# A change to a kernel

A Trainium2 kernel in raw Bass. Each change is traced through the code before it is run; then its result is given, and at the end why.

## The inputs

From the reference program:

~~~python
kernel_name = 'mk_recurrent_d1_jaxref_r2_4894c2'
_drawn_inputs = setup_inputs
def setup_inputs(seed: int=0):
    np.random.seed(seed)
    _w = jnp.asarray
    def _L0_attn_setup():
        import jax, jax.numpy as jnp
        import numpy as np
        LN_EPS = 1e-05
        key = jax.random.key(seed)
        ks = jax.random.split(key, 5)
        B, S, E, H = (4, 512, 512, 16)
        sd = E ** (-0.5)
        return {'x': jax.random.normal(ks[0], (B, S, E), jnp.float32), 'Wq': jax.random.normal(ks[1], (E, E), jnp.float32) * sd, 'Wk': jax.random.normal(ks[2], (E, E), jnp.float32) * sd, 'Wv': jax.random.normal(ks[3], (E, E), jnp.float32) * sd, 'bias_table': jax.random.normal(ks[4], (2 * S - 1, H), jnp.float32) * 0.02, 'ln_gamma': jnp.ones((E,), jnp.float32), 'ln_beta': jnp.zeros((E,), jnp.float32)}
    _L0_attn_in = _L0_attn_setup()
    def _L0_ffn_setup():
        import jax, jax.numpy as jnp
        import numpy as np
        import math
        BETA = 0.9
        THRESHOLD = 1.0
        NUM_STEPS = 5
        ALPHA = 2.0
        @jax.custom_vjp
        def spike_fn(u):
            return (u > 0).astype(u.dtype)
        def _spike_fwd(u):
            return (spike_fn(u), u)
        def _spike_bwd(u, g):
            s = jnp.pi / 2.0 * ALPHA * u
            return (g * (ALPHA / 2.0) / (1.0 + s * s),)
        spike_fn.defvjp(_spike_fwd, _spike_bwd)
        key = jax.random.key(seed)
        k1, k2, k3 = jax.random.split(key, 3)
        n_embd = 512
        x = jax.random.normal(k1, (4, 1024, n_embd), dtype=jnp.float32)
        W_fc = jax.random.normal(k2, (4 * n_embd, n_embd), dtype=jnp.float32) / math.sqrt(n_embd)
        W_proj = jax.random.normal(k3, (n_embd, 4 * n_embd), dtype=jnp.float32) / math.sqrt(4 * n_embd)
        return {'x': x, 'W_fc': W_fc, 'W_proj': W_proj}
    _L0_ffn_in = _L0_ffn_setup()
    _d = {'L0_attn_x': _L0_attn_in['x'], 'L0_attn_Wq': _L0_attn_in['Wq'], 'L0_attn_Wk': _L0_attn_in['Wk'], 'L0_attn_Wv': _L0_attn_in['Wv'], 'L0_attn_bias_table': _L0_attn_in['bias_table'], 'L0_attn_ln_gamma': _L0_attn_in['ln_gamma'], 'L0_attn_ln_beta': _L0_attn_in['ln_beta'], 'L0_ffn_W_fc': _L0_ffn_in['W_fc'], 'L0_ffn_W_proj': _L0_ffn_in['W_proj']}
    _x0 = _d['L0_attn_x']
    _d['L0_attn_x'] = jax.random.normal(jax.random.fold_in(jax.random.key(seed), 1), (8, 1024, 512), dtype=_x0.dtype)
    del _x0
    return _d
def setup_inputs(seed=0):
    import zlib
    import numpy as np
    out = dict(_drawn_inputs(seed))
    spreads = {'L0_attn_ln_gamma': (1.0, 0.2), 'L0_attn_ln_beta': (0.0, 0.1)}
    factors = {'L0_attn_Wq': 6.036, 'L0_attn_Wk': 5.863}
    for name, (base, spread) in spreads.items():
        noise = np.random.default_rng([zlib.crc32(name.encode()), seed]).standard_normal(out[name].shape)
        drawn = base * np.exp(spread * noise) if base else spread * noise
        out[name] = jnp.asarray(drawn.astype(out[name].dtype))
    for name, factor in factors.items():
        out[name] = (out[name] * factor).astype(out[name].dtype)
    return out
~~~

## The kernel

This version passes the check below. Parts that the changes do not touch are left out, as marked.

~~~python
import math
from contextlib import ExitStack
import numpy as np
import concourse.bass as bass
from concourse import mybir
ALU = mybir.AluOpType
ACT = mybir.ActivationFunctionType
F32 = mybir.dt.float32
F16 = mybir.dt.float16
BF16 = mybir.dt.bfloat16
I32 = mybir.dt.int32
AX = mybir.AxisListType.X
P = 128
BANK = 512
# ... lines 15 to 19 left out
EB = 4
FB = 16
# ... lines 22 to 45 left out
def wait(eng, s, value):
    if not (isinstance(value, int) and value <= 0):
        eng.wait_ge(s, value)
class SpikingGate:
    def __init__(self, nc, ctx, d):
        self.nc, self.d = nc, d
        sem = lambda name: ctx.enter_context(nc.semaphore(name))
        sb = lambda name, shape: ctx.enter_context(nc.sbuf_tensor(name, shape, F32))
# ... lines 54 to 73 left out
        self.multiplied = sem("multiplied")
        self.last_counted = sem("last_counted")
        self.gate_stored = sem("gate_stored")
    def load_base(self, eng, c):
        wait(eng, self.gate_stored, c * 32)
        eng.dma_start(self.base[:], self.d["x"].rearrange("(c t p) e -> c p t e", p=P, t=4)[c]).then_inc(self.base_loaded, 16)
    def multiply(self, c, t):
        pool, gate, product, done = self.nc.gpsimd, self.gate[:, t, :], self.product[:, t, :], (c * 4 + t) * 3
        if t == 0:
            pool.wait_ge(self.norm_loaded, 32)
            pool.wait_ge(self.base_loaded, c * 16 + 16)
        pool.wait_ge(self.gated, c * 4 + t + 1)
        self.nc.gpsimd.tensor_tensor(product, gate, self.beta, ALU.mult).then_inc(self.multiplied, 1)
        pool.wait_ge(self.multiplied, done + 1)
        self.nc.gpsimd.tensor_tensor(self.base[:, t, :], self.base[:, t, :], product, ALU.add).then_inc(self.multiplied, 1)
        pool.wait_ge(self.multiplied, done + 2)
        self.nc.gpsimd.tensor_tensor(gate, gate, self.gamma, ALU.mult).then_inc(self.multiplied, 1)
        pool.wait_ge(self.multiplied, done + 3)
    def last_step(self, n, gate):
        pool, NC = self.nc.gpsimd, self.d["x"].shape[0] // 512
        if n < 36:
# ... lines 95 to 98 left out
            if adds:
                self.nc.gpsimd.tensor_tensor(gate[:, t, :], gate[:, t, :], spare, ALU.add).then_inc(self.last_counted, 1)
# ... lines 101 to 104 left out
        else:
# ... lines 106 to 114 left out
            op.then_inc(self.multiplied, 1)
            pool.wait_ge(self.multiplied, (NC - 1) * 12 + n - 35)
    def store(self, eng, c, gate=None):
        eng.wait_ge(self.multiplied, c * 12 + 12)
        for name, tiles in (("gate", self.gate if gate is None else gate), ("base", self.base[:])):
            eng.dma_start(self.d[name].rearrange("(c t p) e -> c p t e", p=P, t=4)[c], tiles).then_inc(self.gate_stored, 16)
    def count_spikes(self, c, t, i):
        dve, y, spikes = self.nc.vector, self.y[:, t, :], self.spikes[:, t, :]
        if i == 0:
            dve.wait_ge(self.y_ready, c * 4 + t + 1)
            wait(dve, self.multiplied, c * 12)
# ... lines 126 to 151 left out
HG = 4
S = 1024
# ... lines 154 to 156 left out
TW = S
TABLE_COLS = S - 1 + P
# ... lines 159 to 173 stand in the diff
        self.nc = nc
        sem = lambda name: ctx.enter_context(nc.semaphore(name))
        shared = ctx.enter_context(nc.sbuf_tensor("x_or_queries", [P, 3, 4, 512], F32))
        half = lambda i: shared[:, i].rearrange("p a n -> p (a n)").bitcast(F16)
        self.x_in, self.xn = shared[:, 0], shared[:, 1]
        self.xn_part = half(2).rearrange("p (a t n) -> p a t n", a=2, t=4)
        self.turns = shared[:, 0].rearrange("p a n -> p (a n)").rearrange("p (j t n) -> p j t n", j=4, t=2)
        self.turn_part = half(1).rearrange("p (a j t n) -> p a j t n", a=2, j=4, t=2)
        self.nat = half(0).rearrange("p (w a s) -> p w a s", w=2, a=2)
        self.qst = half(1).rearrange("p (j s) -> p j s", j=HG)
        self.kst = half(2).rearrange("p (j s) -> p j s", j=HG)
        self.ones_set = sem("first_ones_set")
# ... lines 186 to 211 left out
    def subtracted(self, pool, G, par, half):
        n, sub, step = G * 2 + half, self.sub, self.sub_step
        base = n * 6
        pool.wait_ge(self.ln_done, n + 1)
        wait(pool, self.rows_ps, n - 1)
        wait(pool, step, base)
        columns = lambda r: self.subT[:, half, :, :, r].rearrange("p q j -> p j q")
        self.nc.gpsimd.tensor_tensor(sub[:, 0], self.nmax[:, par, :, half * 4:half * 4 + 4], self.lnd[:, half],
                                     ALU.subtract).then_inc(step, 1)
        for r in range(2):
            pool.wait_ge(step, base + 2 * r + 1)
            self.nc.gpsimd.tensor_tensor(columns(r), sub[:, r], self.unit[:], ALU.mult).then_inc(step, 1)
            pool.wait_ge(step, base + 2 * r + 2)
            self.nc.gpsimd.tensor_tensor(sub[:, r + 1], sub[:, r], columns(r), ALU.subtract).then_inc(step, 1)
        pool.wait_ge(step, base + 5)
        self.nc.gpsimd.tensor_tensor(columns(2), sub[:, 2], self.unit[:], ALU.mult).then_inc(step, 1)
# ... lines 228 to 240 left out
    def load_rows(self, sp, qst, G, half):
        sp.wait_ge(self.rows_read, G * 2 + half + 1)
        for j in range(HG):
            sp.dma_start(qst[ROWS:ROWS + SUBTRACTED, j, half * 512:(half + 1) * 512],
                         self.sub_rows[j * HD:j * HD + SUBTRACTED, half, :]).then_inc(self.rows_loaded[half], 16)
    def stack(self, sp, nat, qst, kst):
        for j in range(HG):
            rows = slice(j * HD, (j + 1) * HD)
            for dst, at, src, part in ((qst, 0, 0, 0), (kst, 0, 1, 0), (qst, 1, 0, 0),
                                       (kst, 1, 1, 1), (qst, 2, 0, 1), (kst, 2, 1, 0)):
                sp.dma_start(dst[at * HD:(at + 1) * HD, j, :], nat[rows, src, part, :]).then_inc(self.stacked[j], 16)
PAIRS = FB // 2
HALF = 256
RINGW = 3
PRODUCTS = 7
# ... lines 256 to 262 stand in the diff
        pt = lambda name, shape, dt: ctx.enter_context(nc.psum_tensor(name, shape, dt))
        sem = lambda name: ctx.enter_context(nc.semaphore(name))
        ident = w["ident"]
        y_ready = spiking.y_ready
        x_in, xn, xn_part = first.x_in, first.xn, first.xn_part
        turns = first.turns
        turn_part = first.turn_part
        xnT = sb("xnT_part", [P, 2, 2, EB, 512], F16)
        other = spiking.recurrence_or_probs[:, 0].rearrange("p a n -> p (a n)").bitcast(F16)
        xnS = [sb("xnS_part", [P, 2, 4, 2, HALF], F16),
# ... lines 273 to 294 left out
        ones_set = sem("ones_set")
# ... lines 296 to 321 left out
        xn_ready = sem("xn_ready")
        turns_made = sem("turns_made")
# ... lines 324 to 326 left out
        xs_ps = sem("xs_ps")
        xs_hi = sem("xs_hi")
        xs_lo = sem("xs_lo")
        xn_hi = sem("xn_hi")
# ... lines 331 to 337 stand in the diff
        snapped = sem("snapped")
        combined = sem("combined")
# ... lines 340 to 346 left out
        tokens = spiking.gate_or_tokens
        raw_fc = [spiking.recurrence_or_probs[:, q] for q in range(4)]
        raw_pr = [tokens[:, 4 * k:4 * k + 4] for k in range(3)] + [spiking.x_or_gate[:]]
# ... lines 350 to 363 left out
        def made_into(p, m, part):
            if m == 0:
                return w["fc"][:, p % RINGW, 0:2, part]
            if m == 1:
                return w["fc"][:, p % RINGW, FROM_A22, part]
            return w["fc"][:, p % RINGW, 2 * m - 2:2 * m, part]
# ... lines 370 to 372 left out
        def square_of(n):
# ... lines 374 to 376 left out
                return flat(w["pr"][:, 1, 4 * (n - 4):4 * (n - 4) + 4, :]).bitcast(BF16)
# ... lines 378 to 383 stand in the diff
            elif f < 3:
                wait(eng, proj_done, (c - 1) * (FB - 1) + f + FB - 3)
            else:
                wait(eng, y_ps, c * 4)
        @block.sync
        def _(sp):
            def load_x(c):
                if c == 1:
                    sp.wait_ge(xs_ps, 4)
                sp.dma_start(x_in[:], d["x"].rearrange("(c t p) e -> c p t e", p=P, t=4)[c]).then_inc(x_loaded, 16)
# ... lines 394 to 405 stand in the diff
                if c == 0:
# ... lines 407 to 413 stand in the diff
                if c == 0:
                    load_x(1)
# ... lines 416 to 418 left out
                if c == 1:
                    sp.wait_ge(fc_lo, PAIRS * 4)
                    for dst, name in ((spiking.gamma, "gamma"), (spiking.beta, "beta")):
                        sp.dma_start(dst, bass.AP(tensor=d[name].tensor, offset=0, ap=[[0, P], [1, 512]])).then_inc(norm_loaded, 16)
                    sp.wait_ge(pr_lo, FB)
                if c >= 1:
                    spiking.load_base(sp, c - 1)
# ... lines 426 to 428 left out
                if c == 4:
                    sp.wait_ge(w_lo, 12)
                    sp.wait_ge(xt_stored, 64)
                    for half in range(2):
# ... lines 433 to 438 stand in the diff
                    sp.wait_ge(pr_lo, 8)
# ... lines 440 to 442 left out
                    sp.wait_ge(fc_lo, PAIRS * 4)
# ... lines 444 to 451 stand in the diff
                if c == NC - 1:
                    first.load_rows(sp, first.qst, 0, 0)
            norm_loaded = spiking.norm_loaded
            heads = d["table_ext"].shape[0] // NC
            load_x(0)
# ... lines 457 to 467 left out
        def _(pool):
            def sum_quarters(p):
# ... lines 470 to 474 left out
                nc.gpsimd.tensor_tensor(s1, a21, a22, ALU.add).then_inc(fc_summed, 1)
                pool.wait_ge(fc_summed, p * 4 + 1)
                nc.gpsimd.tensor_tensor(s2, s1, a11, ALU.subtract).then_inc(fc_summed, 1)
                nc.gpsimd.tensor_tensor(s3, a11, a21, ALU.subtract).then_inc(fc_summed, 1)
                pool.wait_ge(fc_summed, p * 4 + 3)
                nc.gpsimd.tensor_tensor(s4, a12, s2, ALU.subtract).then_inc(fc_summed, 1)
            def make_turns(c):
                b11, b21, b12, b22 = (xn[:, 2 * s:2 * s + 2, k * HALF:(k + 1) * HALF] for s in range(2) for k in range(2))
                pool.wait_ge(xn_ready, c * 4 + 4)
                nc.gpsimd.tensor_tensor(turns[:, TURN_3], b22, b12, ALU.subtract).then_inc(turns_made, 1)
                pool.wait_ge(turns_made, c * 4 + 1)
                nc.gpsimd.tensor_tensor(turns[:, TURN_2], turns[:, TURN_3], b11, ALU.add).then_inc(turns_made, 1)
# ... lines 487 to 492 stand in the diff
                                    base=0, pattern=[[-1, P]], channel_multiplier=1).then_inc(ident_step, 1)
# ... lines 494 to 498 left out
            make_turns(0)
            for p in range(1, 5):
                sum_quarters(p)
# ... lines 502 to 518 stand in the diff
            def take_bank(i):
                if last_read[i]:
                    pe.wait_ge(*last_read[i])
            def turn_quarter(c, j):
                take_bank(j % 2)
                pe.wait_ge(turn_hi, (c - 1) * 4 + j + 1)
                pe.wait_ge(turn_lo, (c - 1) * 4 + j + 1)
                for part in range(2):
                    for k in range(2):
                        for t in range(2):
                            at = part * BANK + k * HALF + t * P
                            last = nc.tensor.transpose(turned_bank(j)[:, at:at + P], turn_part[:, part, j, t, k * P:(k + 1) * P],
                                                       w["identh"][:])
                last.then_inc(xs_ps, 1)
                last_read[j % 2] = (xs_copied, (c - 1) * 8 + j * 2 + 2)
            def column_sums(n):
# ... lines 535 to 546 left out
                for c in range(4):
                    part = square_of(n)[:, c * BANK:(c + 1) * BANK]
# ... lines 549 to 555 left out
            def transpose(k):
                if k == 0:
                    pe.wait_ge(ident_step, 3)
                    pe.wait_ge(xn_ready, 4)
# ... lines 560 to 562 left out
            def transpose_turn(j):
                pe.wait_ge(turns_made, j + 1)
                pe.wait_ge(fc_largest, j + 1)
                for k in range(2):
                    for t in range(2):
                        at = k * HALF + t * P
                        last = nc.tensor.transpose(ps_y[:, j, at:at + P], turns[:, j, t, k * P:(k + 1) * P], ident[:])
                last.then_inc(xs_ps, 1)
            def product(n, i):
                c, p = n // PAIRS, n % PAIRS
                par = c % 2
                if i == 0:
                    if n < PAIRS:
# ... lines 576 to 578 left out
                        pe.wait_ge(fc_loaded[s], (n // RINGW + 1 - made_in(s)) * 16)
                    if n == 0:
# ... lines 581 to 587 stand in the diff
                elif i == 2:
# ... lines 589 to 596 stand in the diff
                elif i == 4:
                    pe.wait_ge(snapped, n * 4 + 2)
                elif i == 5:
# ... lines 600 to 605 stand in the diff
                    for a, b in TERMS:
                        if i in (0, 1, 5):
                            moving = xnT[:, par, b, k if i == 0 else k + 2, HALF if i == 5 else 0:512 if i == 5 else HALF]
                        else:
                            moving = xnS[par][:, b, {2: TURN_2, 3: TURN_3, 4: TURN_1, 6: TURN_4}[i], k, :]
# ... lines 611 to 613 left out
                last.then_inc(multiplied, 1)
# ... lines 615 to 700 left out
            pe.wait_ge(ones_set, 1)
# ... lines 702 to 718 left out
        def _(act):
# ... lines 720 to 734 left out
            def quarters_hi(p, m):
                if m == 0:
                    act.wait_ge(scale_step[FC], STEPS_OF[FC])
                    if p >= RINGW:
                        act.wait_ge(multiplied, (p - RINGW + 1) * PRODUCTS)
# ... lines 740 to 742 left out
                nc.scalar.activation(made_into(p, m, 0), made_from(p, m), ACT.Copy, scale=work[:, SCALE_FC:SCALE_FC + 1]).then_inc(fc_hi, 1)
# ... lines 744 to 746 left out
            def load_quarters(n):
# ... lines 748 to 752 left out
                act.wait_ge(multiplied, (n - RINGW + 1) * PRODUCTS)
# ... lines 754 to 759 left out
            def qkv_hi(m, k):
# ... lines 761 to 763 left out
                nc.scalar.activation(w["qkv"[m]][:, 0, k, :], raw_qkv[m][:, k, :], ACT.Copy, scale=work[:, c:c + 1]).then_inc(w_hi, 1)
            def root(c):
                act.wait_ge(stat_ready, c * 9 + 9)
                nc.scalar.activation(rs[:, 1, :], rs[:, 0, :], ACT.Ln).then_inc(var_logged, 1)
                act.wait_ge(var_logged, c + 1)
                nc.scalar.activation(rs[:, 2, :], rs[:, 1, :], ACT.Exp, scale=-0.5).then_inc(rstd_guess, 1)
            def first_hi(k):
                act.wait_ge(xt_ps, k + 1)
                nc.scalar.activation(xnT[:, 0, 0, k, :], first_bank(k), ACT.Copy).then_inc(xt_hi, 1)
            def first_turn_hi(j):
                act.wait_ge(xs_ps, j + 1)
                nc.scalar.activation(xnS[0][:, 0, j].rearrange("p k s -> p (k s)"), ps_y[:, j, :], ACT.Copy).then_inc(xs_hi, 1)
# ... lines 776 to 788 stand in the diff
                    if c == 1:
                        act.wait_ge(fc_lo, 8)
                act.wait_ge(xs_ps, c * 4 + j + 1)
                for part in range(2):
                    nc.scalar.activation(xnS[c % 2][:, part, j].rearrange("p k s -> p (k s)"),
                                         turned_bank(j)[:, part * BANK:(part + 1) * BANK], ACT.Copy).then_inc(xs_copied, 1)
            def fetch_x(c):
                act.wait_ge(turn_lo, (c - 1) * 4)
                nc.scalar.dma_start(x_in[:], d["x"].rearrange("(c t p) e -> c p t e", p=P, t=4)[c]).then_inc(x_loaded, 16)
            def first_qk_hi(q):
# ... lines 799 to 805 stand in the diff
                i = (n - LAST + PAIRS - 2) * 4 + s
                if not 0 <= i < FIRST_TILES:
# ... lines 808 to 814 left out
            def hid_hi(nf):
# ... lines 816 to 820 left out
                nc.scalar.activation(hid_part[:, f % 4, 0, :], hid[:, f % 2, :], ACT.Copy).then_inc(hi_done, 1)
            def snapshot(n, i):
                act.wait_ge(multiplied, n * PRODUCTS + (1, 3, 5)[i])
                if n:
                    act.wait_ge(combined, (n - 1) * 3 + (1, 3, 2)[i])
                nc.scalar.activation(snap[:, i, :], sum_a, ACT.Copy).then_inc(snapped, 1)
            def take_sum(n):
                act.wait_ge(multiplied, n * PRODUCTS + 6)
                wait(act, sq_done, 2 * n - 1)
                nc.scalar.activation(u12, sum_a, ACT.Copy).then_inc(snapped, 1)
            def copy_y(c, t):
                into = spiking.last_y if c == NC - 1 else y
                if t == 0:
                    if c == NC - 1:
                        act.wait_ge(spiking.gate_stored, (NC - 1) * 32)
                    else:
                        wait(act, spiking.counted, c * 20)
                    if c == 0:
                        act.wait_ge(fc_lo, PAIRS * 4)
                act.wait_ge(y_ps, c * 4 + t + 1)
# ... lines 841 to 861 stand in the diff
                    square_part(*SQUARE_AT[n])
                    square_part(SQUARE_AT[n][0], SQUARE_AT[n][1] + 1)
                if n in QKV_AT:
                    qkv_hi(QKV_AT[n], 0)
                if n == 2 * PAIRS + 3:
                    root_scale(QKV, 2, (0.5, 0.25))
            def after_second(n):
                c, p = n // PAIRS, n % PAIRS
                if n < PAIRS - 1:
                    quarters_hi(n + 1, 0)
                    quarters_hi(n + 1, 1)
# ... lines 873 to 882 stand in the diff
                    copy_turned(TURN_AT[n][0], TURN_AT[n][1])
                    if TURN_AT[n][1] and TURN_AT[n][0] < NC - 1:
                        fetch_x(TURN_AT[n][0] + 1)
                if n in QKV_AT:
                    qkv_hi(QKV_AT[n], 1)
            def after_third(n):
                c, p = n // PAIRS, n % PAIRS
                if n < PAIRS - 1:
                    quarters_hi(n + 1, 2)
# ... lines 892 to 901 stand in the diff
                    qkv_hi(QKV_AT[n], 2)
            def after_fourth(n):
                c, p = n // PAIRS, n % PAIRS
                if n == 0:
# ... lines 906 to 913 stand in the diff
                if n in SQUARE_AT:
# ... lines 915 to 920 left out
            def step(n):
                snapshot(n, 0)
                if PAIRS <= n + RINGW - 1 <= LAST:
# ... lines 924 to 968 left out
        def _(dve):
# ... lines 970 to 985 left out
            def quarters_lo(p, m):
                dve.wait_ge(fc_hi, p * 4 + m + 1)
                nc.vector.scalar_tensor_tensor(made_into(p, m, 1), made_from(p, m), work[:, SCALE_FC:SCALE_FC + 1], made_into(p, m, 0),
                                               ALU.mult, ALU.subtract).then_inc(fc_lo, 1)
            def projection_lo(f):
                dve.wait_ge(pr_hi, f + 1)
                nc.vector.scalar_tensor_tensor(w["pr"][:, 1, f, :], raw_pr[f // 4][:, f % 4, :], work[:, SCALE_PR:SCALE_PR + 1],
                                               w["pr"][:, 0, f, :], ALU.mult, ALU.subtract).then_inc(pr_lo, 1)
            def qkv_lo(m, k):
                c = SCALE_Q + m
                dve.wait_ge(w_hi, m * 4 + k + 1)
                nc.vector.scalar_tensor_tensor(w["qkv"[m]][:, 1, k, :], raw_qkv[m][:, k, :], work[:, c:c + 1], w["qkv"[m]][:, 0, k, :],
                                               ALU.mult, ALU.subtract).then_inc(w_lo, 1)
# ... lines 999 to 1032 left out
            def statistics(c, t):
                if t == 0:
                    dve.wait_ge(x_loaded, c * 16 + 16)
                wait(dve, stat_ready, (c - 1) * 9 + t + 5)
                nc.vector.bn_stats(stats[:, t, :], x_in[:, t, :]).then_inc(stat_ready, 1)
            def variances(c):
                wait(dve, xn_ready, c * 4)
                dve.wait_ge(stat_ready, c * 9 + 4)
                nc.vector.memset(rs[:, 7, :], 0.0)
                for t in range(4):
                    nc.vector.bn_aggr(mv[:, t, :], stats[:, t, :]).then_inc(stat_ready, 1)
                dve.wait_ge(stat_ready, c * 9 + 8)
                wait(dve, newton, c * 4)
                nc.vector.tensor_scalar(rs[:, 0, :], mv[:, :, 1], LN_EPS, None, ALU.add).then_inc(stat_ready, 1)
            def refine(c):
                dve.wait_ge(rstd_guess, c + 1)
                nc.vector.tensor_tensor(rs[:, 3, :], rs[:, 2, :], rs[:, 2, :], ALU.mult).then_inc(newton, 1)
                dve.wait_ge(newton, c * 4 + 1)
                nc.vector.tensor_tensor(rs[:, 4, :], rs[:, 3, :], rs[:, 0, :], ALU.mult).then_inc(newton, 1)
                dve.wait_ge(newton, c * 4 + 2)
                nc.vector.tensor_scalar(rs[:, 5, :], rs[:, 4, :], -0.5, 1.5, ALU.mult, ALU.add).then_inc(newton, 1)
                dve.wait_ge(newton, c * 4 + 3)
                nc.vector.tensor_tensor(rs[:, 6, :], rs[:, 5, :], rs[:, 2, :], ALU.mult).then_inc(newton, 1)
            def normalise(c, t):
                if t == 0:
                    dve.wait_ge(newton, c * 4 + 4)
# ... lines 1059 to 1065 stand in the diff
                dve.wait_ge(xt_hi, k + 1)
                nc.vector.tensor_tensor(xnT[:, 0, 1, k, :], first_bank(k), xnT[:, 0, 0, k, :], ALU.subtract).then_inc(xt_lo, 1)
            def first_turn_lo(j, n):
                dve.wait_ge(xs_hi, n + 1)
                nc.vector.tensor_tensor(xnS[0][:, 1, j].rearrange("p k s -> p (k s)"), ps_y[:, j, :],
                                        xnS[0][:, 0, j].rearrange("p k s -> p (k s)"), ALU.subtract).then_inc(xs_lo, 1)
# ... lines 1072 to 1082 stand in the diff
                nc.vector.scalar_tensor_tensor(first.nat[:, which, 1, half * 512:(half + 1) * 512], ps_t[:, q % 2, :],
                                               SCALE if which == 0 else 1.0, first.nat[:, which, 0, half * 512:(half + 1) * 512],
                                               ALU.mult, ALU.subtract).then_inc(first.qk_read, 1)
            def first_max(n, s):
                i = (n - LAST + PAIRS - 2) * 4 + s
# ... lines 1088 to 1091 left out
                if i == 0:
                    dve.wait_ge(multiplied, (NC - 1) * PAIRS * PRODUCTS)
# ... lines 1094 to 1111 left out
            def hid_lo(nf):
# ... lines 1113 to 1116 left out
                nc.vector.tensor_tensor(hid_part[:, f % 4, 1, :], hid[:, f % 2, :], hid_part[:, f % 4, 0, :],
                                        ALU.subtract).then_inc(lo_done, 1)
            def combine(n, i):
                out, bank, m = ((u11, sum_b, 0), (u22, sum_c, 2), (u21, sum_c, 1))[i]
                dve.wait_ge(multiplied, n * PRODUCTS + (2, 4, 7)[i])
                dve.wait_ge(snapped, n * 4 + (1, 3, 2)[i])
                nc.vector.tensor_tensor(out, bank, snap[:, m, :], ALU.add).then_inc(combined, 1)
            def count(n, q):
                c, p = n // PAIRS, n % PAIRS
                if c == 0 or not 2 <= p < 6:
                    return
# ... lines 1128 to 1141 stand in the diff
                hid_lo(2 * n - 2)
                first_max(n, 0)
# ... lines 1144 to 1188 stand in the diff
                if n in FIRST_QK_MID:
                    first_qk_lo(FIRST_QK_MID[n])
                if n == 2 * PAIRS + 1:
# ... lines 1192 to 1194 left out
                if n == 2 * PAIRS + 2:
# ... lines 1196 to 1198 left out
                if n == 2 * PAIRS + 4:
# ... lines 1200 to 1207 left out
            nc.vector.memset(ones[:], 1.0).then_inc(ones_set, 1)
# ... lines 1209 to 1234 left out
SUBTRACTED = 3
# ... lines 1236 to 1241 left out
ROUNDS, NEWTON, HALF_EXPONENT = 3, {19: 0, 20: 1, 21: 2}, 1.8352578702531598e-20
# ... lines 1243 to 1253 left out
def attention(nc, d, w, spiking, first, NB):
    NG = 4 * NB
    NC = 2 * NB
    with ExitStack() as ctx:
        sb = lambda name, shape, dt: ctx.enter_context(nc.sbuf_tensor(name, shape, dt))
        pt = lambda name, shape, dt: ctx.enter_context(nc.psum_tensor(name, shape, dt))
        sem = lambda name: ctx.enter_context(nc.semaphore(name))
# ... lines 1261 to 1263 left out
        kst = [first.kst, sb("kst", [P, HG, S], F16)]
# ... lines 1265 to 1390 left out
        def _(sp):
# ... lines 1392 to 1420 left out
            def slot(b, hg):
# ... lines 1422 to 1436 left out
                if s.finish and s.done == 0 and s.step == 0:
                    sp.wait_ge(spiking.gate_stored, NC * 32)
# ... lines 1439 to 1464 left out
        def _(pe):
# ... lines 1466 to 1577 left out
            def slot(b, hg):
                s = Slot(b, hg)
                if s.g == 0:
                    pe.wait_ge(first.ones_set, 1)
# ... lines 1582 to 1599 left out
        def _(act):
# ... lines 1601 to 1612 left out
            def root(F):
                half = F % 2
                act.wait_ge(fin_stat, F * 9 + 9)
                nc.scalar.activation(frs[:, half, 1, :], frs[:, half, 0, :], ACT.Ln).then_inc(fin_log, 1)
                act.wait_ge(fin_log, half + 1)
                nc.scalar.activation(frs[:, half, 2, :], frs[:, half, 1, :], ACT.Exp, scale=-0.5).then_inc(fin_guess, 1)
            def take_last():
                F, hg = 2 * NB - 1, HG - 1
                act.wait_ge(tr_ps, NG * 2)
                nc.scalar.activation(tok[:, (F + 1) % 3 * 4:(F + 1) % 3 * 4 + 4, hg * P:(hg + 1) * P],
                                     misc[:].rearrange("p (q e) -> p q e", q=4), ACT.Copy).then_inc(tr_read, 1)
            def prelude_takes(s, h):
# ... lines 1625 to 1633 left out
                if h in s.values and s.values[h][1] and s.scores:
                    c = s.values[h][0]
                    act.wait_ge(v_ps, s.g * 2 + 2 + c + 1)
                    nc.scalar.activation(val[:, 1 - s.par, c * 4:c * 4 + 4, :].rearrange("p a n -> p (a n)"), prelude_bank(c)[0][:],
                                         ACT.Copy, scale=w["unscale"][:, 1:2]).then_inc(v_read, 1)
            def slot(b, hg):
                s = Slot(b, hg)
                for k in range(SLOT_STEPS):
                    if s.g == 0 and k == 0:
                        act.wait_ge(spiking.gated, (NC - 1) * 4)
                        act.wait_ge(spiking.multiplied, (NC - 1) * 12)
# ... lines 1645 to 1665 left out
        def _(dve):
# ... lines 1667 to 1683 left out
            def copy_acc(g, par, half):
# ... lines 1685 to 1687 left out
                nc.vector.tensor_tensor(outT[:, half, :].rearrange("p (q n) -> p q n", q=4),
                                        acc[:].rearrange("p (q n) -> p q n", q=4),
                                        prefix[:, par, half * 4:half * 4 + 4].unsqueeze(2).broadcast_to([P, 4, P]),
                                        ALU.add).then_inc(acc_read, 1)
            def take_qk(g, u):
# ... lines 1693 to 1695 left out
                hi = nat[:, which, 0, c * 512:(c + 1) * 512]
# ... lines 1697 to 1731 left out
            def newton_by_bits(F, m):
                half = F % 2
                variance, guess, step = (frs[:, half, i, :] for i in (0, 2, 3))
                done = (F * ROUNDS + m) * 3
# ... lines 1736 to 1750 left out
            def newton(F):
                half = F % 2
                done = (2 * NB - 2) * ROUNDS * 3 + half * 4
# ... lines 1754 to 1873 left out
def attention_gated_by_spikes(nc, x, fcT, prT, qT, kT, vT, tableT, gamma, beta, out):
    tokens = x.shape[0]
    xnT = nc.dram_tensor("xnT", [tokens // 512, 2, EB * P, 512], F16).ap()
    fc_made = nc.dram_tensor("fc_made", [PAIRS, P, PRODUCTS * 2 * 2 * P], F16).ap()
    gate = nc.dram_tensor("gate", [tokens, EB * P], F32).ap()
# ... lines 1879 to 1883 left out
    with ExitStack() as ctx:
        sb = lambda name, shape, dt: ctx.enter_context(nc.sbuf_tensor(name, shape, dt))
# ... lines 1886 to 1889 left out
        spiking = SpikingGate(nc, ctx, d)
        first = FirstGroup(nc, ctx)
# ... lines 1892 to 1923 left out
~~~

## The check

Each version is built for the chip and then run in the instruction-level simulator with its race detector on. The run must end, and the outputs must be finite and agree with the reference within bounds. A version can fail by a data race, a semaphore race, a deadlock, NaN or inf, wrong values, a read of memory that it has not written, or a refusal by the build. The simulator fills memory that was never written with NaN and refuses most reads of bytes that still belong to an earlier tile.

## Change 1, to the kernel above

~~~diff
--- before.py
+++ after.py
@@ -159,15 +159,15 @@
 ROWS = 3 * HD
 TILE_LAG = 3
 WEIGH_LAG = 3
-TURN_AT = {c * 8 + 5 + (c == 0) + h: (c + 1, 2 * h) for c in range(15) for h in range(2)}
+TURN_AT = {6: (1, 0), 7: (1, 2)}
 FIRST_TILES = 2 * (SLOT_STEPS - TILE_LAG)
 FIRST_QK_MID = {14 * 8 + 6: 1}
 FIRST_QK_END = {14 * 8 + 5: 0, 14 * 8 + 6: 2, 14 * 8 + 7: 3}
 SQUARE_AT = {14: (0, 0), 15: (1, 0), 16: (2, 0)}
 QKV_AT = {22: 0, 23: 1, 30: 2}
 QKV_LO_AT = {23: 0, 30: 1, 31: 2}
-TURNS_AT = ({4: (0, 1), 5: (2, 3)}, {3: (0, 1), 4: (2, 3)})
-TURNS_LO_AT = ({5: (0, 1), 6: (2, 3)}, {4: (0, 1), 5: (2, 3)})
+TURNS_AT = ({4: (0, 1), 5: (2, 3)}, {6: (0, 1), 7: (2, 3)}, {5: (0,), 6: (1, 2), 7: (3,)})
+TURNS_LO_AT = ({5: (0, 1), 6: (2, 3)}, {6: (0, 1), 7: (2, 3)}, {5: (0,), 6: (1, 2), 7: (3,)})
 GATES_AT = ({4: (0,), 5: (1,), 6: (2,)}, {4: (0,), 6: (1, 2)})
 class FirstGroup:
     def __init__(self, nc, ctx):
@@ -256,7 +256,7 @@
 FROM_A12, FROM_S2, FROM_S3, FROM_S1, FROM_S4, FROM_A22 = 1, 2, 3, 4, 5, 6
 TURN_3, TURN_2, TURN_1, TURN_4 = 0, 1, 2, 3
 def feed_forward(nc, d, w, spiking, first, NC):
-    TURNED = 2 * 4 * EB * 16
+    TURNED = 2 * EB * 2 * 16
     LAST = NC * PAIRS - 1
     with ExitStack() as ctx:
         sb = lambda name, shape, dt: ctx.enter_context(nc.sbuf_tensor(name, shape, dt))
@@ -331,7 +331,8 @@
         xn_lo = sem("xn_lo")
         turn_hi = sem("turn_hi")
         turn_lo = sem("turn_lo")
-        xt_turned = sem("xt_turned")
+        xt_turned = [sem(f"xt_turned{q}") for q in range(4)]
+        sum_made = sem("sum_made")
         xs_copied = sem("xs_copied")
         xt_stored = sem("xt_stored")
         multiplied = sem("fc_multiplied")
@@ -378,6 +379,21 @@
             return flat(w["qkv"[n - 8]][:, 1]).bitcast(BF16)
         def made_in(s):
             return len(range(s, PAIRS, RINGW))
+        def prepared(n, k):
+            n -= k
+            if n == 1:
+                return 1
+            if n == PAIRS:
+                return 2
+            c = (n + 1) // PAIRS + 1
+            return c if n > PAIRS and n % PAIRS == PAIRS - 1 and c < NC else None
+        def wait_turned(eng, c):
+            if c > 0:
+                for q in range(4):
+                    eng.wait_ge(xt_turned[q], c * TURNED)
+        def natural(par, part, q):
+            k, half = ((2, HALF), (0, 0), (0, HALF), (2, 0))[q]
+            return xnT[:, par, part, k:k + 2, half:half + HALF]
         def hidden_free(eng, c, f):
             if f >= 4:
                 wait(eng, proj_done, c * (FB - 1) + f - 3)
@@ -394,12 +410,14 @@
             def turn(c, par):
                 wait(sp, multiplied, (c - 1) * PAIRS * PRODUCTS)
                 wait(sp, xt_stored, (c - 1) * 32)
-                for part, done in ((0, xn_hi), (1, xn_lo)):
-                    for t in range(4):
-                        sp.wait_ge(done, (c - 1) * 4 + t + 1)
-                        for k in range(EB):
-                            sp.dma_start(xnT[:, par, part, k, t * P:(t + 1) * P], xn_part[:, part, t, k * P:(k + 1) * P],
-                                         transpose=True).then_inc(xt_turned, 16)
+                for q, tokens_half, k_half in ((2, 1, 0), (0, 1, 1), (1, 0, 0), (3, 0, 1)):
+                    sp.wait_ge(xn_hi, c * 4 - 2 + 2 * tokens_half)
+                    sp.wait_ge(xn_lo, c * 4 - 2 + 2 * tokens_half)
+                    for part in range(2):
+                        for t in (2 * tokens_half, 2 * tokens_half + 1):
+                            for k in (2 * k_half, 2 * k_half + 1):
+                                sp.dma_start(xnT[:, par, part, k, t * P:(t + 1) * P], xn_part[:, part, t, k * P:(k + 1) * P],
+                                             transpose=True).then_inc(xt_turned[q], 16)
             def load_qkv(m, name):
                 sp.dma_start(raw_qkv[m], d[name].rearrange("(k p) n -> p k n", p=P)).then_inc(loaded[8 + m], 16)
             def chunk(c, par):
@@ -407,7 +425,7 @@
                     sp.wait_ge(xt_hi, 4)
                     sp.wait_ge(xt_lo, 4)
                 else:
-                    sp.wait_ge(xt_turned, c * TURNED)
+                    wait_turned(sp, c)
                 for part in range(2):
                     sp.dma_start(d["xnT"][:, part].rearrange("c (k p) s -> c p k s", p=P)[c],
                                  xnT[:, par, part]).then_inc(xt_stored, 16)
@@ -433,6 +451,9 @@
                         for part in range(2):
                             sp.dma_start(spiking.xT_first[:, part, :, half * 512:(half + 1) * 512],
                                          d["xnT"].rearrange("c a (k p) s -> c a p k s", p=P)[half, part]).then_inc(first_loaded, 16)
+                if 0 < c < NC - 2:
+                    sp.wait_ge(xn_ready, c * 4 + 8)
+                    load_x(c + 2)
                 if c < NC - 1:
                     turn(c + 1, 1 - par)
                 if c == 0:
@@ -444,8 +465,9 @@
                     load_qkv(2, "vT")
                 if c == NC - 2:
                     sp.wait_ge(first.qk_read, 4)
-                    sp.wait_ge(xt_turned, (NC - 1) * TURNED)
-                    sp.wait_ge(xs_ps, NC * 4)
+                    wait_turned(sp, NC - 1)
+                    sp.wait_ge(turn_hi, (NC - 1) * 4)
+                    sp.wait_ge(turn_lo, (NC - 1) * 4)
                     first.stack(sp, first.nat, first.qst, first.kst)
                 if c >= 1:
                     spiking.store(sp, c - 1)
@@ -487,6 +509,16 @@
                 nc.gpsimd.tensor_tensor(turns[:, TURN_1], b12, b11, ALU.subtract).then_inc(turns_made, 1)
                 pool.wait_ge(turns_made, c * 4 + 3)
                 nc.gpsimd.tensor_tensor(turns[:, TURN_4], b21, turns[:, TURN_2], ALU.subtract).then_inc(turns_made, 1)
+            def join_quarter(c, q, done):
+                if done == 0:
+                    pool.wait_ge(xn_hi, c * 4)
+                    pool.wait_ge(xn_lo, c * 4)
+                pool.wait_ge(xt_turned[q], c * TURNED)
+                nc.gpsimd.tensor_tensor(xn[:, q, :].rearrange("p (k s) -> p k s", k=2), natural(c % 2, 0, q), natural(c % 2, 1, q),
+                                        ALU.add).then_inc(sum_made, 1)
+            def turned_sum(c, q, a, b, op, done):
+                pool.wait_ge(sum_made, (c - 2) * 8 + done)
+                nc.gpsimd.tensor_tensor(xn[:, q, :], xn[:, a, :], xn[:, b, :], op).then_inc(sum_made, 1)
             nc.gpsimd.memset(ident[:], 0.0).then_inc(ident_step, 1)
             pool.wait_ge(ident_step, 1)
             nc.gpsimd.affine_select(out=ident[:], in_=ident[:], compare_op=ALU.not_equal, fill=1.0,
@@ -502,17 +534,25 @@
             make_turns(1)
             for p in range(5, PAIRS):
                 sum_quarters(p)
-            for c in range(1, NC):
-                if c < NC - 1:
-                    make_turns(c + 1)
-                else:
-                    pool.wait_ge(xt_turned, (NC - 1) * TURNED)
-                    nc.gpsimd.memset(first.kst[ROWS:ROWS + SUBTRACTED], 1.0).then_inc(first.ones_set, 1)
-                    pool.wait_ge(first.ones_set, 1)
-                for t in range(4):
+            for c in range(1, NC - 1):
+                join_quarter(c + 1, 2, 0)
+                join_quarter(c + 1, 0, 1)
+                turned_sum(c + 1, 0, 0, 2, ALU.subtract, 2)
+                spiking.multiply(c - 1, 0)
+                join_quarter(c + 1, 1, 3)
+                turned_sum(c + 1, 2, 2, 1, ALU.subtract, 4)
+                turned_sum(c + 1, 1, 0, 1, ALU.add, 5)
+                join_quarter(c + 1, 3, 6)
+                turned_sum(c + 1, 3, 3, 1, ALU.subtract, 7)
+                for t in range(1, 4):
                     spiking.multiply(c - 1, t)
-                    if c == NC - 1 and t == 0:
-                        first.subtracted(pool, 0, 0, 0)
+            wait_turned(pool, NC - 1)
+            nc.gpsimd.memset(first.kst[ROWS:ROWS + SUBTRACTED], 1.0).then_inc(first.ones_set, 1)
+            pool.wait_ge(first.ones_set, 1)
+            for t in range(4):
+                spiking.multiply(NC - 2, t)
+                if t == 0:
+                    first.subtracted(pool, 0, 0, 0)
         @block.tensor
         def _(pe):
             last_read = [None, None]
@@ -581,7 +621,7 @@
                         pe.wait_ge(xt_lo, 4)
                         pe.wait_ge(xt_hi, 4)
                     elif p == 0:
-                        pe.wait_ge(xt_turned, c * TURNED)
+                        wait_turned(pe, c)
                     wait(pe, snapped, n * 4)
                 elif i == 1:
                     wait(pe, combined, n * 3)
@@ -589,8 +629,8 @@
                     if n == 0:
                         pe.wait_ge(xs_hi, 4)
                         pe.wait_ge(xs_lo, 4)
-                    elif p == 0:
-                        pe.wait_ge(xs_copied, c * 8)
+                    elif n == PAIRS:
+                        pe.wait_ge(xs_copied, 8)
                     pe.wait_ge(snapped, n * 4 + 1)
                 elif i == 3:
                     pe.wait_ge(combined, n * 3 + 1)
@@ -600,6 +640,10 @@
                     pe.wait_ge(snapped, n * 4 + 3)
                 else:
                     pe.wait_ge(combined, n * 3 + 2)
+                if n > PAIRS and p == 0 and i in (2, 3, 4, 6):
+                    made = (c - 1) * 4 + {2: 2, 3: 2, 4: 3, 6: 4}[i]
+                    pe.wait_ge(turn_hi, made)
+                    pe.wait_ge(turn_lo, made)
                 bank = (sum_a, sum_b, sum_a, sum_c, sum_a, sum_a, sum_c)[i]
                 m = 0
                 for k in range(2):
@@ -776,13 +820,19 @@
             def part_hi(c, t):
                 act.wait_ge(xn_ready, c * 4 + t + 1)
                 if t == 0:
-                    wait(act, xt_turned, (c - 1) * TURNED)
+                    wait_turned(act, c - 1)
                 nc.scalar.activation(xn_part[:, 0, t, :], xn[:, t, :], ACT.Copy).then_inc(xn_hi, 1)
             def turned_hi(c, j):
-                if j == 0:
-                    act.wait_ge(turns_made, c * 4 + 4)
-                    act.wait_ge(xn_lo, c * 4)
-                nc.scalar.activation(turn_part[:, 0, j], turns[:, j], ACT.Copy).then_inc(turn_hi, 1)
+                if c == 1:
+                    if j == 0:
+                        act.wait_ge(turns_made, c * 4 + 4)
+                        act.wait_ge(xn_lo, c * 4)
+                    nc.scalar.activation(turn_part[:, 0, j], turns[:, j], ACT.Copy).then_inc(turn_hi, 1)
+                else:
+                    if j == 0:
+                        act.wait_ge(multiplied, (c - 1) * PAIRS * PRODUCTS)
+                    act.wait_ge(sum_made, (c - 2) * 8 + (3, 6, 6, 8)[j])
+                    nc.scalar.activation(xnS[c % 2][:, 0, j].rearrange("p k s -> p (k s)"), xn[:, j, :], ACT.Copy).then_inc(turn_hi, 1)
             def copy_turned(c, j):
                 if j == 0:
                     wait(act, multiplied, (c - 1) * PAIRS * PRODUCTS)
@@ -799,7 +849,7 @@
                 which, half = q // 2, q % 2
                 act.wait_ge(first.qk_ps, q + 1)
                 if q == 0:
-                    act.wait_ge(turn_lo, (NC - 1) * 4)
+                    act.wait_ge(xn_ready, NC * 4)
                 nc.scalar.activation(first.nat[:, which, 0, half * 512:(half + 1) * 512], ps_t[:, q % 2, :], ACT.Copy,
                                      scale=SCALE if which == 0 else 1.0).then_inc(first.qk_hi, 1)
             def first_sum(n, s):
@@ -841,21 +891,16 @@
                 nc.scalar.activation(into[:, t, :], ps_y[:, t, :], ACT.Copy, scale=w["unscale"][:, 0:1]).then_inc(y_ready, 1)
             def after_first(n):
                 c, p = n // PAIRS, n % PAIRS
-                if c == 0 and p == 2:
-                    root(1)
-                if 0 < c < NC - 1 and p == 1:
-                    root(c + 1)
+                if prepared(n, 1):
+                    root(prepared(n, 1))
                 if 1 <= n <= PAIRS:
                     projection_hi(2 * n - 2)
                     projection_hi(2 * n - 1)
                 if c and p == 1:
                     copy_y(c - 1, 0)
-                if 0 < c < NC - 1 and p == 2:
-                    part_hi(c + 1, 0)
-                    part_hi(c + 1, 1)
-                if c == 0 and p == 3:
-                    part_hi(1, 0)
-                    part_hi(1, 1)
+                if prepared(n, 2):
+                    part_hi(prepared(n, 2), 0)
+                    part_hi(prepared(n, 2), 1)
                 if c and 3 <= p < 7:
                     spiking.sigmoid(c - 1, p - 3, 0)
                 if n in SQUARE_AT:
@@ -873,10 +918,8 @@
                 if c and p == 1:
                     copy_y(c - 1, 1)
                     copy_y(c - 1, 2)
-                if 0 < c < NC - 1 and p == 2:
-                    part_hi(c + 1, 2)
-                if c == 0 and p == 3:
-                    part_hi(1, 2)
+                if prepared(n, 2):
+                    part_hi(prepared(n, 2), 2)
                 if c and 3 <= p < 7:
                     spiking.sigmoid(c - 1, p - 3, 1)
                 if n in TURN_AT:
@@ -892,10 +935,8 @@
                     quarters_hi(n + 1, 3)
                 if c and p == 1:
                     copy_y(c - 1, 3)
-                if 0 < c < NC - 1 and p == 2:
-                    part_hi(c + 1, 3)
-                if c == 0 and p == 3:
-                    part_hi(1, 3)
+                if prepared(n, 2):
+                    part_hi(prepared(n, 2), 3)
                 if c and 3 <= p < 7:
                     spiking.sigmoid(c - 1, p - 3, 2)
                 if n in QKV_AT:
@@ -906,8 +947,8 @@
                     root_scale(PROJ, 1, (0.5,))
                 if n < PAIRS - 1:
                     store_quarters(n + 1)
-                if c < NC - 1 and p in TURNS_AT[c > 0]:
-                    for j in TURNS_AT[c > 0][p]:
+                if c < NC - 1 and p in TURNS_AT[min(c, 2)]:
+                    for j in TURNS_AT[min(c, 2)][p]:
                         turned_hi(c + 1, j)
                 if n in TURN_AT:
                     copy_turned(TURN_AT[n][0], TURN_AT[n][1] + 1)
@@ -1059,7 +1100,11 @@
                     if c == 1:
                         dve.wait_ge(xt_ps, 4)
                         dve.wait_ge(turns_made, 4)
-                    wait(dve, xs_ps, c * 4)
+                    if c <= 2:
+                        wait(dve, xs_ps, c * 4)
+                    else:
+                        dve.wait_ge(turn_hi, (c - 1) * 4)
+                        dve.wait_ge(turn_lo, (c - 1) * 4)
                 nc.vector.tensor_scalar(xn[:, t, :], x_in[:, t, :], mv[:, t, 0:1], rs[:, 6, t:t + 1],
                                         ALU.subtract, ALU.mult).then_inc(xn_ready, 1)
             def first_lo(k):
@@ -1072,11 +1117,15 @@
             def part_lo(c, t):
                 dve.wait_ge(xn_hi, (c - 1) * 4 + t + 1)
                 if t == 0:
-                    wait(dve, xt_turned, (c - 1) * TURNED)
+                    wait_turned(dve, c - 1)
                 nc.vector.tensor_tensor(xn_part[:, 1, t, :], xn[:, t, :], xn_part[:, 0, t, :], ALU.subtract).then_inc(xn_lo, 1)
             def turned_lo(c, j):
                 dve.wait_ge(turn_hi, (c - 1) * 4 + j + 1)
-                nc.vector.tensor_tensor(turn_part[:, 1, j], turns[:, j], turn_part[:, 0, j], ALU.subtract).then_inc(turn_lo, 1)
+                if c == 1:
+                    nc.vector.tensor_tensor(turn_part[:, 1, j], turns[:, j], turn_part[:, 0, j], ALU.subtract).then_inc(turn_lo, 1)
+                else:
+                    hi, lo = (xnS[c % 2][:, part, j].rearrange("p k s -> p (k s)") for part in range(2))
+                    nc.vector.tensor_tensor(lo, xn[:, j, :], hi, ALU.subtract).then_inc(turn_lo, 1)
             def first_qk_lo(q):
                 which, half = q // 2, q % 2
                 dve.wait_ge(first.qk_hi, q + 1)
@@ -1128,14 +1177,15 @@
                 spiking.count_spikes(c - 1, p - 2, q)
             def step(n):
                 c, p = n // PAIRS, n % PAIRS
-                ahead, late = c < NC - 1, c == 0
+                ahead = c < NC - 1
+                begun, refined, split = prepared(n, 0), prepared(n, 1), (prepared(n, 2), prepared(n, 3))
                 square(2 * n - 1)
                 first_max(n - 1, 3)
-                if ahead and p == 0 + late:
-                    statistics(c + 1, 0)
+                if begun:
+                    statistics(begun, 0)
                 count(n, 0)
-                if ahead and p == 3 + late:
-                    part_lo(c + 1, 2)
+                if split[1]:
+                    part_lo(split[1], 2)
                 if c and p == 7:
                     spiking.gate_tile(c - 1, 3)
                 combine(n, 0)
@@ -1144,45 +1194,48 @@
                 if 1 <= n <= PAIRS:
                     projection_lo(2 * n - 2)
                     projection_lo(2 * n - 1)
-                if ahead and p == 0 + late:
+                if n in QKV_LO_AT:
+                    qkv_lo(QKV_LO_AT[n], 0)
+                if begun:
                     for t in range(1, 4):
-                        statistics(c + 1, t)
-                if ahead and p == 1 + late:
-                    refine(c + 1)
-                    normalise(c + 1, 0)
-                    normalise(c + 1, 1)
+                        statistics(begun, t)
+                if refined:
+                    refine(refined)
+                    normalise(refined, 0)
+                    normalise(refined, 1)
                 count(n, 1)
-                if ahead and p == 2 + late:
-                    part_lo(c + 1, 0)
-                if ahead and p == 3 + late:
-                    part_lo(c + 1, 3)
+                if split[0]:
+                    part_lo(split[0], 0)
+                if split[1]:
+                    part_lo(split[1], 3)
                 if c and p in GATES_AT[ahead]:
                     for t in GATES_AT[ahead][p]:
                         spiking.gate_tile(c - 1, t)
                 count(n, 2)
                 if n in QKV_LO_AT:
-                    for k in range(3):
-                        qkv_lo(QKV_LO_AT[n], k)
+                    qkv_lo(QKV_LO_AT[n], 1)
                 hid_lo(2 * n - 1)
                 first_max(n, 1)
+                if n in QKV_LO_AT:
+                    qkv_lo(QKV_LO_AT[n], 2)
                 if n < PAIRS - 1:
                     quarters_lo(n + 1, 0)
-                if ahead and p == 1 + late:
-                    normalise(c + 1, 2)
+                if refined:
+                    normalise(refined, 2)
                 count(n, 3)
                 combine(n, 1)
-                if ahead and p == 0 + late:
-                    variances(c + 1)
+                if begun:
+                    variances(begun)
                 if n < PAIRS - 1:
                     for m in range(1, 4):
                         quarters_lo(n + 1, m)
-                if ahead and p == 1 + late:
-                    normalise(c + 1, 3)
+                if refined:
+                    normalise(refined, 3)
                 count(n, 4)
-                if ahead and p == 2 + late:
-                    part_lo(c + 1, 1)
-                if ahead and p in TURNS_LO_AT[c > 0]:
-                    for j in TURNS_LO_AT[c > 0][p]:
+                if split[0]:
+                    part_lo(split[0], 1)
+                if ahead and p in TURNS_LO_AT[min(c, 2)]:
+                    for j in TURNS_LO_AT[min(c, 2)][p]:
                         turned_lo(c + 1, j)
                 if n in QKV_LO_AT:
                     qkv_lo(QKV_LO_AT[n], 3)
~~~

### Trace

1. Hunks, in order.
- `TURN_AT` shrinks to chunk 1 only, so `fetch_x` is called once (n=7, chunk 2). `TURNS_AT` and `TURNS_LO_AT` get a third table.
- `TURNED` goes from 512 to 256; `xt_turned` becomes four semaphores; `sum_made` is new.
- New helpers `prepared`, `wait_turned`, `natural`.
- `turn` issues the transposes by quarter; `chunk` loads x(c+2) into `x_in`; the waits before `first.stack` change.
- Pool: `join_quarter` and `turned_sum` write `xn`; `make_turns` stays for chunks 0 and 1 only.
- PE `product`: waits on `turn_hi`/`turn_lo` for c ≥ 2.
- ACT and DVE: `turned_hi`/`turned_lo` write `xnS` from `xn`; `first_qk_hi` and `normalise` waits change; the schedule follows `prepared`.

2. Constants. x is 8×1024 tokens, so NC=16, PAIRS=8, LAST=127. Each quarter q gets 2 parts × 2 t × 2 k = 8 DMAs × 16 = 128 per chunk. The new line reads `TURNED = 2 * EB * 2 * 16` = 2·4·2·16 = 256. The passing constant, 2·4·4·16 = 512, counted 32 DMAs on one semaphore, and the new `turn` still issues 32, now over four semaphores: 512/4 = 128 each. So does each `xt_turned[q]` reach `c * TURNED`?

3. Recount of `turn`. The outer loop has four tuples, q = 2, 0, 1, 3, each once. Inside it, `for part in range(2)`, `for t in (2 * tokens_half, 2 * tokens_half + 1)` and `for k in (2 * k_half, 2 * k_half + 1)` give 2·2·2 = 8 `dma_start` calls, each `.then_inc(xt_turned[q], 16)`. After turn(1) each semaphore holds 128. After turn(c) it holds 128c, provided `turn` is called once per chunk. The printed call is `if c < NC - 1: turn(c + 1, 1 - par)`, once per `chunk`. No other printed line increments `xt_turned`, and the diff shows every renamed use of it, since the old single semaphore became a list. The waits demand 256c.

4. Who waits first. `chunk(0)` takes the `c == 0` branch (`xt_hi`, `xt_lo`), stores xnT, calls `load_x(1)` and then `turn(1, 1)`: each `xt_turned[q]` ends at 128. `chunk(1)` begins with `wait_turned(sp, 1)`, that is `sp.wait_ge(xt_turned[0], 256)`. The only instructions that could add the missing 128 are the transposes of `turn(2, 0)`, and they stand later in the same `chunk(1)` on the same SP stream, behind this wait. The Trainium skill, DMA: Bandwidth & Descriptors, states that a semaphore wait is taken on the issuing sequencer before dispatch, so SP issues nothing past it. SP waits for an increment that only SP can produce later: a cycle on one engine, independent of timing. The loop that calls `chunk` is in left-out lines 457 to 467; the signature `chunk(c, par)` and the c−1, c+1 indices inside it are unchanged, and the finding uses the order inside `chunk(1)`, with `chunk(0)` taken to run once before it.

5. The other engines pile up behind it. PE at n=8, i=0 runs `wait_turned(pe, 1)` for 256 and stops. ACT: `prepared(10, 2)` gives n−k=8, chunk 2, and `part_hi(2, 0)` waits `wait_turned(act, 1)`; ACT stops earlier still, at `snapshot(8, 0)`, which needs `multiplied` ≥ 57. DVE stops at `combine(8, 0)`, needing `multiplied` ≥ 58. Pool, after `sum_quarters(7)`, enters `join_quarter(2, 2, 0)`, waits `xn_hi` ≥ 8, which needs `part_hi(2, 3)`, never reached. Every engine is therefore stuck by step n=8. Even in total the semaphores could reach only 15·128 = 1920 against a last wait of 15·256 = 3840.

6. Can anything fail before n=8? The schedule for chunk 1: `prepared(n, 0)` = 1 at n=1 (statistics), `prepared(n, 1)` at n=2 (root, refine, normalise), `prepared(n, 2)` at n=3, `prepared(n, 3)` at n=4. The old code had `p == 0 + late` = 1, 2, 3, 4 on DVE, root at p=2 and `part_hi(1, ·)` at p=3 on ACT. These coincide. For n<8 no other value is returned: n−k=7 fails `n > PAIRS`, and negative values fail all three tests.

7. turn(1) reading `xn_part`. First tuple, tokens_half=1: waits `xn_hi`, `xn_lo` ≥ 1·4−2+2 = 4. `part_lo` waits `xn_hi` ≥ (c−1)·4+t+1, so the count starts at chunk 1, and 4 means t=0..3 are written. DVE order is `part_lo` t=0, 1 at n=3 and t=2, 3 at n=4, so the count 2 used for tokens_half=0 covers t=0, 1. Each read is covered by its wait. The destination `xnT[:, 1]` is first written here; the 32 destinations (part, k, t) are disjoint and complete: q=2 (t 2,3; k 0,1), q=0 (t 2,3; k 2,3), q=1 (t 0,1; k 0,1), q=3 (t 0,1; k 2,3). All come from SP, a single transposing stream.

8. Chunk 1 turns. `TURNS_AT[0]` = {4, 5} and `TURNS_LO_AT[0]` = {5, 6} keep their values, and the `c == 1` branches of `turned_hi`/`turned_lo` hold the old instructions with the waits `turns_made` ≥ 8 and `xn_lo` ≥ 4. The old `TURN_AT` for c=0 gave 5+1+h = 6, 7 mapped to (1,0), (1,2), equal to the new table. `normalise(1, 0)` takes `c <= 2` and waits `xs_ps` ≥ 4, the earlier value. `fetch_x(2)` at n=7 waits `turn_lo` ≥ 4 before writing `x_in`, which aliases `turns`; the readers `turned_hi` precede `turned_lo` through `turn_hi`. DVE at n=8 starts `statistics(2, 0)` after `x_loaded` ≥ 48, a legal read, before it stalls. No race or unwritten read appears before the stall.

9. Build legality of new operands. `join_quarter`: Pool `tensor_tensor` with two fp16 SBUF inputs `xnT[:, par, part, k:k+2, half:half+256]`, shape [128, 2, 256], output `xn[:, q, :]` fp32 viewed as [128, 2, 256]; no PSUM operand. `turned_hi` copies `xn[:, j, :]` (512 fp32) into `xnS[..][:, 0, j]` flattened to 2·256 = 512 fp16. No SBUF or PSUM tensor is added. Four more semaphores are taken; the total cannot be formed because declarations are left out, against the 256 on the core, of which some are reserved, per the Trainium skill, Trainium Kernel Development and Optimization.

10. Later places, never reached. `sum_made` counts 8 per chunk from chunk 2: join2=1, join0=2, T3=3, join1=4, slot 2=5, slot 1=6, join3=7, slot 3=8, matching `(3, 6, 6, 8)[j]` and the `done` values 2, 4, 5, 7. `turned_sum(…, 1, 0, 1, add, 5)` overwrites `xn[:, 1]` after its reader at count 5 has finished. `natural` maps q=2 to (k 0, half 256), q=0 to (2, 256), q=1 to (0, 0), q=3 to (2, 0), agreeing with the tuples of `turn`. `load_x(c + 2)` waits `xn_ready` ≥ 4c+8, the end of `normalise(c+1)`. These counts agree with each other, and none bears on the first failure.

11. Weighing. One fault is certain on every schedule: `xt_turned[q]` gains 128 per chunk while `wait_turned` asks for 256c, and SP blocks at the head of `chunk(1)` on increments that only its own later `turn(2)` would give. Steps 6 to 8 found nothing that fails sooner. A build refusal over semaphore count or the mixed-dtype Pool add is possible but unsupported by the printed lines. The version is expected to deadlock.

Verdict before the run: it deadlocks (chance of passing: 2 in 100).

### Result

The version deadlocked.

~~~text
DeadlockException: Deadlock detected!
simulate(): machine quiescent with 5 timeline(s) still parked — deadlock:
  Core 0: SP waits for an instruction of its own.
  Core 0: SP is stuck at I-120 (EventSemaphore, just before kernel.py:430): xt_turned0 (Sem187) is 128 and must be >= 256. SP I-146 (DmaTransposeAnt, kernel.py:419) would add 16, but comes 20 instructions after this wait, on the same engine; 111 more instructions would add to it.
  Core 0: DVE is stuck at I-16364 (EventSemaphore, just before kernel.py:1172): fc_multiplied (Sem194) is 56 and must be >= 58. PE I-2503 (Matmult, kernel.py:655) would add 1, but comes 7 instructions after I-2496, where PE is stuck; 839 more instructions would add to it.
  Core 0: PL is stuck at I-1048 (EventSemaphore, just before kernel.py:517): xn_hi (Sem183) is 4 and must be >= 8. ACT I-12669 (Activation, kernel.py:824) would add 1, but comes 45 instructions after I-12598, where ACT is stuck; 55 more instructions would add to it.
  Core 0: ACT is stuck at I-12598 (EventSemaphore, just before kernel.py:876): fc_multiplied (Sem194) is 56 and must be >= 57. PE I-2503 (Matmult, kernel.py:655) would add 1, but comes 7 instructions after I-2496, where PE is stuck; 839 more instructions would add to it.
  Core 0: PE is stuck at I-2496 (EventSemaphore, just before kernel.py:655): xt_turned0 (Sem187) is 128 and must be >= 256. SP I-146 (DmaTransposeAnt, kernel.py:419) would add 16, but comes 20 instructions after I-120, where SP is stuck; 111 more instructions would add to it.
~~~

## Trying a fix

Steps 3 and 4 found this fault: the message's xt_turned0, 128 against 256, is SP at the head of chunk(1), with its own later turn(2) as the supplier. TURNED must be 128, eight transposes of 16; correcting the constant mends every wait_turned and join_quarter together.

~~~diff
--- before.py
+++ after.py
@@ -257,5 +257,5 @@
 TURN_3, TURN_2, TURN_1, TURN_4 = 0, 1, 2, 3
 def feed_forward(nc, d, w, spiking, first, NC):
-    TURNED = 2 * EB * 2 * 16
+    TURNED = 2 * EB * 16
     LAST = NC * PAIRS - 1
     with ExitStack() as ctx:
~~~

With TURNED at 128, turn(1) satisfies SP and PE, so chunk(1) can reach turn(2), and each later chunk adds exactly what its waits require. No storage or semaphore is added. The risk is a later fault that the early stop hid, in the reuse of xn, xnS or xnT; the printed sum_made, turn_hi and turn_lo counts agree, so a pass is likely. Chance of passing: 88 in 100.

The patched version passed the check.

The pass confirms that 128 matches what each quarter's semaphore gains per chunk, and that no later fault stops the simulated run; it was not run on a chip. The patch cures the fault at the shared constant. Each wait still covers all eight transposes, no order beyond that is added, and the four-way split is kept. The printed lines show no second place to mend.

## Why change 1 failed

The deciding rule is arithmetic from the code: a wait that is to cover every transpose of a chunk must ask for what its own semaphore gains per chunk; asking for more can leave it without a supplier, and asking for less leaves transposes uncovered. The passing kernel kept it with 2 × 4 × 4 × 16 = 512 for 32 transposes on one semaphore. A chip would hang too (not run): the Trainium skill, Debugging Trainium Hangs, names unsatisfiable semaphore waits as a cause of hangs.

The trace in hindsight. Steps 3 to 5 decided it and hold: they gave the shortfall, the order on SP and the five stalls before the run. Step 4 rested on the left-out loop that calls `chunk`, and the message confirms the order it assumed. Step 9 could not total the semaphores; the run reached the simulator, so the build accepted them and the fp16-to-fp32 Pool add. The patched version's pass agrees with the `sum_made` counts and the quarter map of step 10, which the first run never reached.

To carry over. When a change spreads a set of DMAs from one semaphore over several, recount the DMAs that increment each new semaphore, multiply by what each adds (16 here), and compare that with the per-chunk constant in the waits. Where the constant asks for more, check whether the missing increments come only after the wait, as they do when the engine that waits issues them later in its own stream.
